# A change to a kernel

A Trainium2 kernel in raw Bass. Each change is traced through the code before it is run; then its result is given, and at the end why.

## The inputs

The reference program's inputs, by name, type and shape:

~~~text
L0_attn_x: float32 [1, 1024, 256]
L0_attn_wq: float32 [256, 256]
L0_attn_wk: float32 [256, 256]
L0_attn_wv: float32 [256, 256]
L0_attn_wo: float32 [256, 256]
L0_ffn_gate_weight: float32 [64, 256]
L0_ffn_w_gate: float32 [64, 256, 96]
L0_ffn_w_up: float32 [64, 256, 96]
L0_ffn_w_down: float32 [64, 96, 256]
~~~

## The kernel

This version passes the check below. Parts that the changes do not touch are left out, as marked.

~~~python
import math
from contextlib import ExitStack
import concourse.bass as bass
from concourse import mybir
F32 = mybir.dt.float32
F32R = mybir.dt.float32r
BF16 = mybir.dt.bfloat16
I32 = mybir.dt.int32
U32 = mybir.dt.uint32
ALU = mybir.AluOpType
ACT = mybir.ActivationFunctionType
AX = mybir.AxisListType
P = 128
N = 1024
D = 256
NT = N // P
DC = D // P
H = 16
DK = D // H
HG = 4
G = H // HG
VW = 32
E = 64
K = 8
I = 96
ROW = 320
EXP, DEST, WGT = D, D + K, D + 2 * K
LROW = D + 3 * K
W_ROW = DC * 2 * I + D
MASKED = -1.0e30
# ... lines 31 to 34 left out
EG = 4
QUADS = E // EG
XT = P // EG
SPARE_TILES = (2,) + 7 * (1,) + 8 * (0,)
SPARES = [(q, s) for q in range(QUADS) for s in range(SPARE_TILES[q])]
CAP = P + XT * max(SPARE_TILES)
RING = 4
NB = 2 * EG
LEFT_QUADS = 16
LEFTS = EG * LEFT_QUADS
Q_ROW = EG * W_ROW + (EG + 1) * LROW
BOUNDED = "the tables are made with first slots clamped to PAIRS and experts to E - 1"
B_BANKS, PV_BANKS, A_BANKS = (0, 1, 2), (3, 4), (5, 6, 7)
T_BANKS, GU_BANKS, DOWN_BANKS, LATE_A_BANKS = (0, 1), (2, 3), (4, 5), (6, 7)
HALF = N // 2
CT = NT // 2
# ... lines 51 to 72 stand in the diff
    return P + XT * SPARE_TILES[q]
def a_units(i):
    width = (i + 1) * P
    return [(0, width)] if width <= 512 else [(0, 512), (512, width - 512)]
def key_tiles(c):
    return list(range((c + 1) * CT))
B_STEPS = [(g, c, kt) for g, c in BLOCKS for kt in key_tiles(c)]
def first_step(m):
    return B_STEPS.index(BLOCKS[m] + (0,))
def last_step(m):
    return first_step(m) + len(key_tiles(BLOCKS[m][1])) - 1
def queries(s):
    g, c, kt = B_STEPS[s]
    return max(kt * P - c * HALF, 0), HALF
def on_diagonal(s):
    g, c, kt = B_STEPS[s]
    return kt >= c * CT
def attention_order():
    stream = []
    for m, (g, c) in enumerate(BLOCKS):
        units = [("max", g, i, j, u) for i in range(c * CT, (c + 1) * CT) for j in range(HG)
                 for u in range(len(a_units(i)))]
        lag = 0 if m == 1 else NEG_LAG
        if m:
# ... lines 97 to 112 stand in the diff
            here += [("sort", 0), ("sort", 1), ("sorted",)]
        if s == WEIGHT_STEP:
            here.append(("weights",))
        if s in TILE_STEPS:
# ... lines 117 to 131 left out
    def steps(first, end):
        for s in range(first, end + LAG):
            extra = others(s)
            if s < end:
# ... lines 136 to 144 stand in the diff
                    if j % 2 == 1 or s == end - 1:
                        order.extend(extra[:1])
                        extra = extra[1:]
                order.extend(extra)
            else:
                order.append(("pv", s - LAG))
# ... lines 151 to 153 left out
    stream, late_stream = stream[:late], stream[late:]
# ... lines 155 to 162 left out
def expert_order(late_stream):
    order = [("begin",), ("T", "tile", 0), ("T", "tile", 1)]
    order += [("T", "spare", i) for i in range(SPARE_TILES[0])]
    for n in range(E + DOWN_LAG):
        q, j = divmod(n, EG)
        if n < E:
            order.append(("GU", n))
        if n + 2 < E:
            order.append(("T", "tile", n + 2))
        if j == 2:
            order += [("T", "spare", i) for i in range(spares_until(q + 1), spares_until(q + 2))]
        if n < E:
            order.append(("hidden", n))
            order += late_stream[:1]
            late_stream = late_stream[1:]
        if n >= DOWN_LAG:
            order.append(("D", "tile", n - DOWN_LAG))
        if j == 1 and q:
            order += [("D", "spare", i) for i in range(spares_until(q - 1), spares_until(q))]
    assert not late_stream
    order.append(("leftovers",))
# ... lines 184 to 187 left out
def build(nc, x, cos, sin, w_in, w_out, w_gu, w_down, out):
    ctx = ExitStack()
    with ctx:
        def sb(name, shape, dt=F32):
            return ctx.enter_context(nc.sbuf_tensor(name, shape, dt))
        def sem(name):
            return ctx.enter_context(nc.semaphore(name))
# ... lines 195 to 201 stand in the diff
        rows = sb("rows", [P, NT, ROW])
# ... lines 203 to 213 stand in the diff
        stats = sb("stats", [P, NT, 6])
        moments = sb("moments", [P, NT, 2])
        rstd = sb("rstd", [P, NT])
# ... lines 217 to 233 stand in the diff
        att = sb("att", [P, NT, D])
        logits = sb("logits", [P, NT, E])
        top_v = sb("top_v", [P, NT, K])
# ... lines 237 to 278 left out
        steps_i = sb("steps_i", [P, 1], I32)
        def part_of(flat, n, width, rows_=P):
# ... lines 281 to 288 stand in the diff
            sizes = {n: d for n, d in zip("abcd", dims)}
            return flat[:, first:first + math.prod(dims)].rearrange(f"p ({names}) -> p {names}", **sizes)
        xgT = region(probs_flat, 0, 2, EG, DC * CAP).rearrange("p o j (c n) -> p o j c n", c=DC)
# ... lines 292 to 305 left out
        def front_sb(name, shape, dt=F32):
            return front.enter_context(nc.sbuf_tensor(name, shape, dt))
        cos_sb = front_sb("cos_sb", [P, NT, DK])
        sin_sb = front_sb("sin_sb", [P, NT, DK])
        w_in_sb = front_sb("w_in_sb", [P, DC, WIN])
# ... lines 311 to 323 stand in the diff
        def spare_rows(i):
            q, s = SPARES[i]
# ... lines 326 to 331 left out
        ps = ctx.enter_context(nc.psum_tensor("ps", [P, 8, 512], F32))
# ... lines 333 to 335 left out
        s_rope_tab = sem("rope_tables_loaded")
        s_const = sem("constants_ready")
# ... lines 338 to 345 stand in the diff
        s_ident = sem("identity_ready")
        s_xn = sem("rows_normalised")
# ... lines 348 to 351 left out
        s_vlog = sem("v_and_logits_out")
# ... lines 353 to 369 stand in the diff
        s_chosen = sem("chosen_ready")
# ... lines 371 to 397 left out
        s_turn = sem("tile_may_be_written")
# ... lines 399 to 405 stand in the diff
        a_no = {unit: n for n, unit in enumerate(a_order)}
        first_expert, last_expert = order.index(("begin",)), order.index(("leftovers",))
        early_units = sum(unit in a_no for unit in order[:first_expert])
# ... lines 409 to 426 left out
        def of_quad(numbers, q):
            if q < 0:
# ... lines 429 to 437 stand in the diff
        block = ctx.enter_context(nc.Block())
        @block.sync
        def _(sp):
            xv = x.rearrange("(t p) d -> t p d", p=P)
            w_in_rows = w_in.rearrange("(c p) n -> p c n", p=P)
            for t in range(NT):
                sp.dma_start(x_sb[:, t, :], xv[t]).then_inc(s_x[t], 16)
                if t == 1:
# ... lines 446 to 520 stand in the diff
                    min_val=0, max_val=PAIRS, skip_runtime_bounds_check_because=BOUNDED)
                return v
            def load_rows(q, v):
# ... lines 524 to 527 left out
                for j in range(EG):
                    sp.dma_start(xg[b][:, j, :], slots[bass.ds(v[2 * j], P), 0:LROW]).then_inc(s_xg[b], 16)
                    for i in range(spares_until(q), spares_until(q + 1)):
                        first = P + XT * SPARES[i][1]
                        sp.dma_start(spare_rows(i)[j * XT:(j + 1) * XT, :],
                                     slots[first:PAIRS + CAP, :][bass.ds(v[2 * j], XT), 0:LROW]).then_inc(s_xg[b], 16)
# ... lines 534 to 544 left out
            def load_quad(q):
                v = quad_values(q)
                load_rows(q, v)
# ... lines 548 to 561 stand in the diff
                    place_negmax(3, 0)
            place_negmax(3, 1)
            def left_loads(s):
                b = QUADS % RING
# ... lines 566 to 568 left out
                sp.wait_ge(s_meta, QUADS - RING + 1)
                if isinstance(s, int):
                    sp.wait_ge(s_dn, of_quad(d_no, QUADS - RING))
# ... lines 572 to 587 left out
            for u in range(NB):
                done = 16 * (E // NB)
# ... lines 590 to 594 left out
            for t in range(NT):
                if t < CT:
                    sp.wait_ge(s_ad, a_no[("out", t)] + 1)
                else:
                    sp.wait_ge(s_added, t - CT + 1)
# ... lines 600 to 602 left out
        def _(pool):
            chained = [0]
            def link(ins):
                chained[0] += 1
                ins.then_inc(s_pchain, 1)
                pool.wait_ge(s_pchain, chained[0])
            link(pool.memset(ident[:, :], 0.0))
            pool.affine_select(out=ident[:, :], in_=ident[:, :], compare_op=ALU.not_equal, fill=1.0, base=0,
                               pattern=[[-1, P]], channel_multiplier=1).then_inc(s_ident, 1)
            pool.memset(zero[:, :], 0.0).then_inc(s_zero, 1)
# ... lines 613 to 636 stand in the diff
                    pool.affine_select(out=mask_qk[:, :], in_=mask_qk[:, :], compare_op=ALU.is_ge, fill=MASKED,
                                       base=HALF - P, pattern=[[-1, HALF]], channel_multiplier=1).then_inc(s_const, 1)
                if n == 4:
                    pool.iota(rows[:, :, DEST:DEST + K], [[K * P, NT], [1, K]], base=0, channel_multiplier=K,
                              allow_small_or_imprecise_dtypes=True).then_inc(s_const, 1)
                    pool.iota(part[:, :], [[0, 1]], base=0, channel_multiplier=1,
                              allow_small_or_imprecise_dtypes=True).then_inc(s_const, 1)
                if n == 6:
                    pool.iota(trash[:, :, 0:EG], [[EG * P, 2], [P, EG]], base=PAIRS, channel_multiplier=1,
                              allow_small_or_imprecise_dtypes=True).then_inc(s_const, 1)
                    pool.iota(trash[:, :, EG], [[P, 2]], base=PAIRS + NB * P, channel_multiplier=1,
                              allow_small_or_imprecise_dtypes=True).then_inc(s_const, 1)
                if n == 6:
                    pool.iota(numbers[:, :], [[1, E]], base=0, channel_multiplier=0,
                              allow_small_or_imprecise_dtypes=True).then_inc(s_const, 1)
                    pool.memset(caps[:, 0:EG], float(cap(0))).then_inc(s_const, 1)
                    wide = EG * sum(n > 0 for n in SPARE_TILES)
                    link(pool.memset(caps[:, EG:wide], float(P + XT)))
                    pool.memset(caps[:, wide:E], float(P)).then_inc(s_const, 1)
# ... lines 656 to 687 stand in the diff
                q, j = divmod(n, EG)
# ... lines 689 to 704 left out
            def left(s):
                for j in range(EG):
                    pool.wait_ge(s_meta, s + QUADS + 1)
                    pool.wait_ge(s_y, s * EG + TILES + j + 1)
                    pool.sem_inc(s_turn, 1)
                    pool.indirect_dma_start(y_all[:, :], bass.IndirectOffsetOnAxis(ap=dst_left[:, j:j + 1], axis=0),
                                            y_sb[:, j, :], None).then_inc(s_wr[j], 16)
            with pool.If(more >= 1):
                left(0)
                with pool.If(more >= 2):
# ... lines 715 to 731 stand in the diff
                               ps[:, t % 2, 0:DC * P].rearrange("p (c n) -> p c n", n=P), ACT.Copy).then_inc(s_xTe, 1)
            def v_out(t):
# ... lines 734 to 753 stand in the diff
                    act.wait_ge(s_pv, s - P_SLOTS + 1)
                lo, hi = queries(s)
                n = s * HG + j
                act.wait_ge(s_bp, n + 1)
                act.activation(probs[:, s % P_SLOTS, j, lo:hi], ps[:, B_BANKS[n % len(B_BANKS)], lo:hi],
                               ACT.Exp, scale=DK ** -0.5).then_inc(s_be, 1)
            def att_out(m):
                act.wait_ge(s_pv, last_step(m) + 1)
                if m >= 2:
                    act.wait_ge(s_ap, a_no[("post", m - 2)] + 1)
                act.activation(att_raw[:, m % 2, :], ps[:, PV_BANKS[m % 2], :], ACT.Copy).then_inc(s_acc, 1)
# ... lines 765 to 830 left out
                elif unit[0] == "D" and unit[1] == "tile":
# ... lines 832 to 852 left out
        def _(pe):
# ... lines 854 to 868 left out
            def project_v(t):
                if t >= 2:
                    pe.wait_ge(s_vlog, t - 1)
                else:
                    pe.wait_ge(s_xTe, NT)
                for c in range(DC):
                    last = pe.matmul(ps[:, t % 2, 0:WIN - 2 * D], xnT[:, c, t * P:(t + 1) * P],
                                     w_in_sb[:, c, 2 * D:WIN], start=(c == 0), stop=(c == DC - 1))
# ... lines 877 to 887 stand in the diff
            pe.wait_ge(s_wqk, 16)
            for t in range(NT):
                if t + 1 < NT:
                    x_transpose(t + 1)
                project(t)
# ... lines 893 to 917 stand in the diff
                if c == 1:
                    pe.wait_ge(s_mx, g + 1)
                else:
                    pe.wait_ge(s_ad, a_no[("max", g, CT - 1, HG - 1, 0)] + 1)
                pe.transpose(bank[0:HG * CT, 0:P], mx[:, g % 2, c, :, :].rearrange("p h i -> p (h i)"),
                             ident[:, :]).then_inc(s_ap, 1)
            def total():
                bank = a_free(("total",))
# ... lines 926 to 931 left out
            def sorted_columns():
                bank = a_free(("sorted",))
# ... lines 934 to 936 left out
            def ranks():
                bank = a_free(("ranks",))
# ... lines 939 to 943 left out
            def scores(s, j):
                g, c, kt = B_STEPS[s]
# ... lines 946 to 968 stand in the diff
                    last = pe.matmul(ps[VW * j:VW * (j + 1), PV_BANKS[m % 2], lo:hi], v_aug[:, kt, g * HG + j, :],
                                     probs[:, s % P_SLOTS, j, lo:hi], start=(kt == 0), stop=True, skip_group_check=True)
                last.then_inc(s_pv, 1)
            def post(m):
                if m == EARLY_BLOCKS - 1:
                    pe.wait_ge(s_y, pe_more * EG + TILES)
                bank = a_free(("post", m))
# ... lines 976 to 979 left out
            def spread_columns():
                bank = a_free(("table",))
# ... lines 982 to 984 left out
            def att_transpose(t):
                bank = a_free(("att", t))
# ... lines 987 to 990 left out
            def out_project(t):
                bank = a_free(("out", t))
# ... lines 993 to 997 left out
            def att_transpose_first():
                bank = a_free(("att_first",))
# ... lines 1000 to 1002 left out
            def project_first(t):
# ... lines 1004 to 1006 left out
                pe.matmul(last_out(t), attT[:, 0, t * P:(t + 1) * P], w_out_sb[:, 0, :], start=True, stop=False,
                          skip_group_check=True)
            def att_transpose_second():
                bank = a_free(("att_second",))
# ... lines 1011 to 1014 left out
            def project_second(t):
                pe.wait_ge(s_ad, a_no[("att_second",)] + 1)
                pe.matmul(last_out(t), attT[:, 1, t * P:(t + 1) * P], w_out_sb[:, 1, :], start=False, stop=True,
                          skip_group_check=True).then_inc(s_last, 1)
# ... lines 1019 to 1037 left out
            def tile_gate_up(n):
# ... lines 1039 to 1041 left out
                ready = max([t_no["tile", n]] + [t_no["spare", i] for i in range(spares_until(q), spares_until(q + 1))])
# ... lines 1043 to 1048 left out
            def tile_down(kind, n):
# ... lines 1050 to 1060 left out
                for j in range(EG):
                    last = pe.matmul(ps[j * XT:(j + 1) * XT, DOWN_BANKS[number % 2], 0:D],
                                     hh[:, (EG * q + j) % NB, P + s * XT:P + (s + 1) * XT],
                                     w_all[q % RING][0:I, j, DC * 2 * I:W_ROW], start=True, stop=True,
                                     skip_group_check=True)
# ... lines 1066 to 1099 left out
        def _(dve):
            chained = [0]
            def link(ins):
# ... lines 1103 to 1109 stand in the diff
                link(dve.bn_aggr(moments[:, t, :], stats[:, t, :]))
                dve.tensor_scalar(var_eps[:, t:t + 1], moments[:, t, 1:2], EPS, None, ALU.add).then_inc(s_var, 1)
            def normalise(t):
                dve.wait_ge(s_rstd, sum(t >= border for border in LN_BATCHES))
                dve.tensor_scalar(rows[:, t, 0:D], x_sb[:, t, :], moments[:, t, 0:1], rstd[:, t:t + 1],
                                  ALU.subtract, ALU.mult).then_inc(s_xn, 1)
            def rotate(t):
                dve.wait_ge(s_proj, t + 1)
                if t >= 2:
                    dve.wait_ge(s_rot, t - 1)
                heads = 2 * D // DK
                qk = ps[:, 2 + t % 2, :].rearrange("p (h c) -> p h c", c=DK)
                def table(tab):
                    return tab[:, t, :].rearrange("p (a c) -> p a c", a=1).to_broadcast([P, heads, DK])
                dve.tensor_tensor(rope_c[:, t % 2, :].rearrange("p (h c) -> p h c", c=DK), qk, table(cos_sb),
                                  ALU.mult).then_inc(s_rope, 1)
# ... lines 1126 to 1136 stand in the diff
                    for first in range(t + 1):
                        normalise(first)
            normalise(LN_BATCHES[1])
            dve.wait_ge(s_rope_tab, 32)
            for t in range(NT):
                rotate(t)
# ... lines 1143 to 1150 stand in the diff
            def choose(t):
                if t == 0:
                    dve.wait_ge(s_vlog, NT)
# ... lines 1154 to 1159 left out
                if t + 1 == NT:
# ... lines 1161 to 1163 left out
                    dve.tensor_tensor(top_d[:, :, :], top_v[:, :, :], top_v[:, :, 0:1].to_broadcast([P, NT, K]),
                                      ALU.subtract).then_inc(s_d, 1)
# ... lines 1166 to 1267 left out
            def tables():
                dve.wait_ge(s_ap, a_no[("table",)] + 1)
                bank = a_bank(("table",))
# ... lines 1271 to 1279 left out
            def use_max(g, i, j, u):
                unit = ("max", g, i, j, u)
                lo, width = a_units(i)[u]
                bank = a_bank(unit)[:, 0:width]
                dve.wait_ge(s_ap, a_no[unit] + 1)
                if lo + width == (i + 1) * P:
                    dve.tensor_tensor_reduce(bank, bank, mask_qk[:, HALF - width:HALF], 1.0, TAKEN, ALU.add, ALU.max,
                                             mx[:, g % 2, i // CT, j, i % CT:i % CT + 1]).then_inc(s_ad, 1)
                else:
                    dve.reduce_max(mx_low[:, g % 2, j, i % CT:i % CT + 1], bank, AX.X).then_inc(s_ad, 1)
# ... lines 1290 to 1292 left out
                                      ALU.max).then_inc(s_mx, 1)
            def use_neg(g, c):
# ... lines 1295 to 1303 stand in the diff
                g, q = BLOCKS[m]
                unit = ("post", m)
                dve.wait_ge(s_ap, a_no[unit] + 1)
                bank = a_bank(unit).rearrange("p (t h c) -> p t h c", h=HG, c=VW)
                link(dve.reciprocal(rec[:, :, :].rearrange("p t (h a) -> p t h a", a=1), bank[:, :, :, DK:DK + 1]))
                dve.tensor_tensor(
# ... lines 1310 to 1312 left out
                    ALU.mult).then_inc(s_att, 1)
                dve.wait_ge(s_att, m + 1)
                dve.sem_inc(s_ad, 1)
# ... lines 1316 to 1341 left out
            def destinations(rows_of, first, count, exp, k):
                here = slice(first, first + count)
# ... lines 1344 to 1352 left out
            def meta(q, k):
                b = q % RING
                count = EG + SPARE_TILES[q]
# ... lines 1356 to 1432 left out
            use = {"choose": choose, "total": use_total, "ranks": use_ranks, "weights": weights, "tiles": tiles,
                   "att": use_att, "out": use_out, "att_first": lambda: use_att_half(0),
                   "att_second": lambda: use_att_half(1), "last": add_last, "table": tables, "max": use_max, "neg": use_neg, "post": use_post,
                   "hidden": tile_hidden, "leftovers": leftovers, "sum": add_results, "sort": sort, "sorted": use_sorted}
# ... lines 1437 to 1465 left out
~~~

## The check

Each version is built for the chip and then run in the instruction-level simulator with its race detector on. The run must end, and the outputs must be finite and agree with the reference within bounds. A version can fail by a data race, a semaphore race, a deadlock, NaN or inf, wrong values, a read of memory that it has not written, or a refusal by the build. The simulator fills memory that was never written with NaN and refuses most reads of bytes that still belong to an earlier tile. The race detector takes semaphore waits and drains, with what follows from them, as order. Queue order serves between TensorE's matmuls and transposes, except in the row-tile case below; on another engine it does not order a compute instruction's write after an earlier compute instruction's read, whatever the distance. It also counts as data races, when nothing orders them, two engines on one PSUM bank and 32-partition quadrant, reads included; two matmuls from different row tiles of one tiling mode into one bank and quadrant; and two Pool instructions in which different Q7 cores both read or both write the same 16 partitions, the cores being counted from each operand's start partition. A wait on an engine's compute instruction covers its earlier compute instructions. Most reads of SBUF or PSUM bytes last written under another tensor's name are refused, padding included.

## Change 1, to the kernel above

~~~diff
--- before.py
+++ after.py
@@ -51,22 +51,18 @@
 BLOCKS = ((0, 0), (1, 0), (2, 0), (0, 1), (1, 1), (2, 1), (3, 0), (3, 1))
 AHEAD = 24
 NEG_LAG = 2
-EARLY_V = 4
 LAG = 2
 DOWN_LAG = 2
 P_SLOTS = 4
-CHOOSE_STEP, RANK_STEP, WEIGHT_STEP, SCATTER_STEP = 1, 9, 10, 11
-SORT_STEP = 12
-SCATTER_UNITS = 84
-TILE_STEPS = (16, 18, 20, 21, 22, 24)
+RANK_STEP, WEIGHT_STEP, SCATTER_STEP, SORT_STEP = 0, 1, 2, 4
+SCATTER_UNITS = 100
+TILE_STEPS = (8, 10, 12, 13, 14, 16)
 EARLY_BLOCKS = 6
 SUM_STEPS = (40, 42, 43, 45, 46, 47, 48, 49)
 NEGMAX_QUADS = (10,)
+SUM_LAG = 2
 LATE_POST_STEP, POST_STEP, OUT_STEP = 38, 43, 45
-STAGE_DMAS = 5
-HEAD_ROWS = 4 * DK
-MAX_ROWS = HEAD_ROWS + 2
-SLOTS = 3
+SLOT_ROWS = VW
 def spares_until(q):
     return sum(SPARE_TILES[:max(q, 0)])
 def cap(q):
@@ -97,16 +93,19 @@
             units.insert(lag, ("neg",) + BLOCKS[m - 1])
         stream += units
     stream.append(("neg",) + BLOCKS[-1])
+    first = stream.index(("neg",) + BLOCKS[0]) + 1
+    for t in range(NT):
+        stream.insert(first + t, ("choose", t))
+    for t in range(NT):
+        stream.insert(3 * t + 2, ("v", t))
     order, taken = [], 0
     def ahead(count):
         nonlocal taken
-        while stream and (taken < count or stream[0][0] == "neg"):
+        while stream and (taken < count or stream[0][0] != "max"):
             order.append(stream.pop(0))
             taken += order[-1][0] == "max"
     def others(s):
         here = []
-        if CHOOSE_STEP <= s < CHOOSE_STEP + NT:
-            here.append(("choose", s - CHOOSE_STEP))
         if s == RANK_STEP:
             here += [("total",), ("ranks",)]
         if s == SORT_STEP:
@@ -136,9 +135,6 @@
                 for j in range(HG):
                     n = s * HG + j
                     ahead(AHEAD + n + min(max(n - 32, 0) // 1, 16))
-                    if n == 0:
-                        for t in range(EARLY_V, NT):
-                            order.insert(3 * (t - EARLY_V) + 2, ("v", t))
                     order.append(("b", s, j))
                     if j == 1 and s >= first + LAG:
                         order.append(("pv", s - LAG))
@@ -195,7 +191,6 @@
         def dram(name, shape, dt=F32):
             return nc.dram_tensor(name, shape, dt).ap()
         WIN = 3 * D + E
-        qk_parts = dram("qk_parts", [2 * D, 2, N])
         slots = dram("slots", [PAIRS + CAP, ROW])
         y_all = dram("y_all", [PAIRS + (NB + 2) * P, D])
         x_sb = sb("x_sb", [P, NT, D])
@@ -203,11 +198,9 @@
         w_out_sb = sb("w_out_sb", [P, DC, D])
         ident = sb("ident", [P, P])
         ones = sb("ones", [P, P])
-        ident_b = sb("ident_b", [P, P], BF16)
         ones_b = sb("ones_b", [P, P], BF16)
         zero_b = sb("zero_b", [P, P], BF16)
         before_b = sb("before_b", [P, P], BF16)
-        mask_kq = sb("mask_kq", [P, P], BF16)
         mask_qk = sb("mask_qk", [P, 512], BF16)
         zero = sb("zero", [P, ROW])
         part = sb("part", [P, 1])
@@ -217,17 +210,12 @@
         var_eps = sb("var_eps", [P, NT])
         minus_half = sb("minus_half", [P, NT])
         v_aug = sb("v_aug", [P, NT, H, VW])
-        qz = [sb("qz0", [P, 2, HG, HALF], F32R)]
-        kz = [sb("kz0", [P, 2, HG, HALF], F32R)]
-        second = ExitStack()
-        qz.append(second.enter_context(nc.sbuf_tensor("qz1", [P, 2, HG, HALF], F32R)))
-        kz.append(second.enter_context(nc.sbuf_tensor("kz1", [P, 2, HG, HALF], F32R)))
-        second.close()
-        ring = [sb("tile_bufs", [P, 2 * 2 * HG * HALF])]
+        qT = sb("qT", [P, G, N])
+        kT = sb("kT", [P, G, N])
+        ring = [sb("tile_bufs", [P, max(RING // 2 * Q_ROW, EG * K * D)])]
         mx = sb("mx", [P, 2, 2, HG, CT])
         mx_low = sb("mx_low", [P, 2, HG, CT])
-        neg_hi = sb("neg_hi", [HG * CT, 2, 2, P], F32R)
-        neg_lo = sb("neg_lo", [HG * CT, 2, 2, P], F32R)
+        neg = sb("neg", [HG * CT, 2, 2, P])
         probs = sb("probs", [P, P_SLOTS, HG, HALF])
         att_raw = sb("att_raw", [P, 2, HALF])
         rec = sb("rec", [P, 4, HG])
@@ -281,8 +269,6 @@
             return flat[0:rows_, n * width:(n + 1) * width]
         att_flat = att[:, :, :].rearrange("p t d -> p (t d)")
         probs_flat = probs[:, :, :, :].rearrange("p a h n -> p (a h n)")
-        part_hi = probs_flat[:, 0:4 * N].rearrange("p (b n) -> p b n", n=N).bitcast(F32R)
-        part_lo = probs_flat[:, 4 * N:8 * N].rearrange("p (b n) -> p b n", n=N).bitcast(F32R)
         attT = rows[:, :, :].rearrange("p t r -> p (t r)")[:, 0:DC * N].rearrange("p (c n) -> p c n", c=DC)
         def region(flat, first, *dims):
             names = " ".join("abcd"[:len(dims)])
@@ -311,13 +297,9 @@
         xnT = front_sb("xnT", [P, DC, N])
         rope_c = front_sb("rope_c", [P, 2, 2 * D])
         rope_s = front_sb("rope_s", [P, 2, 2 * D])
-        qk_rot = front_sb("qk_rot", [P, 2, 2 * D])
+        qk_rot = front_sb("qk_rot", [P, 2, 2 * H, SLOT_ROWS])
         front.close()
-        third = ExitStack()
-        qz.append(third.enter_context(nc.sbuf_tensor("qz2", [P, 2, HG, HALF], F32R)))
-        kz.append(third.enter_context(nc.sbuf_tensor("kz2", [P, 2, HG, HALF], F32R)))
-        third.close()
-        ring.append(sb("tile_bufs_b", [P, 2 * 2 * HG * HALF]))
+        ring.append(sb("tile_bufs_b", [P, max(RING // 2 * Q_ROW, EG * K * D)]))
         quads = [ring[b // 2][:, b % 2 * Q_ROW:(b % 2 + 1) * Q_ROW] for b in range(RING)]
         w_all = [region(q, 0, EG, W_ROW) for q in quads]
         xg = [region(q, EG * W_ROW, EG + 1, LROW) for q in quads]
@@ -338,8 +320,6 @@
         s_pchain = sem("pool_chain")
         s_vchain = sem("vector_chain")
         s_zero = sem("zeros_ready")
-        s_blank = [sem(f"spare_rows_zeroed{b}") for b in range(SLOTS)]
-        s_clear = [sem(f"ones_and_zeros_placed{b}") for b in range(SLOTS)]
         s_zeroed = sem("spare_slots_zeroed")
         s_var = sem("variances_ready")
         s_rstd = sem("rstd_ready")
@@ -353,17 +333,17 @@
         s_rope = sem("rope_products")
         s_rot = sem("qk_rotated")
         s_qkT = sem("qk_transposed")
-        s_hi = sem("hi_ready")
-        s_lo = sem("lo_ready")
-        s_parts = [sem(f"parts_stored{n}") for n in ("_of_first_group", "", "_of_second_half")]
-        s_staged = [[sem(f"heads_staged{b}{c}") for c in range(2)] for b in range(SLOTS)]
+        s_pad = sem("head_rows_padded")
+        s_qT = sem("queries_ready")
+        s_kT = sem("keys_ready")
         s_ap = sem("a_unit_made")
         s_ad = sem("a_unit_used")
         s_mx = sem("maxima_ready")
         s_neg = sem("negmax_ready")
-        s_negd = [[sem(f"negmax_placed{b}{c}") for c in range(2)] for b in range(SLOTS)]
+        s_negd = [sem(f"negmax_placed{m}") for m in range(len(BLOCKS))]
         s_bp = sem("scores_made")
         s_be = sem("probs_ready")
+        s_sel = sem("future_keys_zeroed")
         s_pv = sem("pv_done")
         s_acc = sem("att_out")
         s_att = sem("att_normalised")
@@ -399,7 +379,7 @@
         s_last = sem("last_tiles_projected")
         s_added = sem("last_tiles_added")
         s_out = sem("stored")
-        CONSTS = 14
+        CONSTS = 12
         order = attention_order()
         a_order = [unit for unit in order if unit[0] in ("max", "neg", "total", "ranks", "sorted", "table", "post", "att", "out",
                                                          "att_first", "att_second")]
@@ -429,9 +409,8 @@
                 return 0
             return 1 + max([numbers["tile", n] for n in range(EG * q, EG * (q + 1))]
                            + [numbers["spare", i] for i in range(spares_until(q), spares_until(q + 1))])
-        def head_rows(tile, g, j, tile_no, rows_):
-            c, t = divmod(tile_no, CT)
-            return tile[g % SLOTS][0:rows_, c, j, t * P:(t + 1) * P]
+        def head(tile, g, j, first, width):
+            return tile[j * SLOT_ROWS:(j + 1) * SLOT_ROWS, g, first:first + width]
         assert [a_no["att_first",] - a_no["out", t] for t in (CT - 2, CT - 1)] == [2, 1]
         def last_out(t):
             return ps[:, out_banks[t - CT], 0:D]
@@ -446,75 +425,17 @@
                     sp.dma_start(w_in_sb[:, :, 0:2 * D], w_in_rows[:, :, 0:2 * D]).then_inc(s_wqk, 16)
             sp.dma_start(w_in_sb[:, :, 2 * D:WIN], w_in_rows[:, :, 2 * D:WIN]).then_inc(s_w, 16)
             sp.dma_start(w_out_sb[:, :, :], w_out.rearrange("(c p) n -> p c n", p=P)).then_inc(s_w, 16)
-            def clear_max_rows(b):
-                sp.dma_start(qz[b][HEAD_ROWS:MAX_ROWS].bitcast(F32).rearrange("p c h (a n) -> p (c h a) n", n=2 * P),
-                             zero[HEAD_ROWS:MAX_ROWS, 0:2 * P].rearrange("p (a n) -> p a n", a=1)
-                             .to_broadcast([2, HG * CT, 2 * P])).then_inc(s_clear[b], 16)
-            def set_ones(b):
-                sp.wait_ge(s_blank[b], 2)
-                sp.dma_start(kz[b][HEAD_ROWS:MAX_ROWS].bitcast(F32).rearrange("p c h (a n) -> p (c h a) n", n=P),
-                             ones[HEAD_ROWS:MAX_ROWS, :].rearrange("p (a n) -> p a n", a=1)
-                             .to_broadcast([2, HG * NT, P])).then_inc(s_clear[b], 16)
             def zero_spare_slots():
                 for r in range(0, CAP, XT):
                     sp.dma_start(slots[PAIRS + r:PAIRS + r + XT, :], zero[0:XT, :]).then_inc(s_zeroed, 16)
-            def store_parts(c, p0, p1, b0, step, done):
-                n = slice(c * HALF, (c + 1) * HALF)
-                for w, (tile, ready) in enumerate(((part_hi, s_hi), (part_lo, s_lo))):
-                    sp.wait_ge(ready, (c + 1) * CT)
-                    sp.dma_start(qk_parts[:, w, n].rearrange("(b p) n -> p b n", p=P)[p0:p1, b0::step],
-                                 tile[p0:p1, b0::step, n].bitcast(F32)).then_inc(done, 16)
-            def stage_k(g, c):
-                f, n = D + g * HG * DK, slice(c * HALF, (c + 1) * HALF)
-                parts = qk_parts[f:f + HG * DK, :, n]
-                for r, step, src in ((0, 1, parts), (32, 2, parts[:, 1:2]), (33, 2, parts[:, 0:1])):
-                    sp.dma_start(kz[g % SLOTS][r:r // 32 * 32 + 32:step, c, :, :].bitcast(F32),
-                                 src.rearrange("(j f) w n -> (f w) j n", j=HG)).then_inc(s_staged[g % SLOTS][c], 16)
-            def stage_q(g, c):
-                f, n = g * HG * DK, slice(c * HALF, (c + 1) * HALF)
-                for r in (0, 32):
-                    sp.dma_start(qz[g % SLOTS][r:r + 2 * DK, c, :, :].bitcast(F32),
-                                 qk_parts[f:f + HG * DK, :, n].rearrange("(j f) w n -> (f w) j n", j=HG),
-                                 ).then_inc(s_staged[g % SLOTS][c], 16)
-            def stage(g, c):
-                stage_k(g, c)
-                stage_q(g, c)
             def place_negmax(g, c):
                 sp.wait_ge(s_neg, BLOCKS.index((g, c)) + 1)
-                sp.wait_ge(s_clear[g % SLOTS], 16 * (1 + g // SLOTS))
-                for r, src in ((HEAD_ROWS, neg_hi), (HEAD_ROWS + 1, neg_lo)):
-                    sp.dma_start(qz[g % SLOTS][r:r + 1, c, :, :].bitcast(F32).rearrange("o h (i q) -> o (h i) q", q=P),
-                                 src[:, g % 2, c, :].bitcast(F32)).then_inc(s_negd[g % SLOTS][c], 16)
-            sp.wait_ge(s_zero, 2)
-            store_parts(0, 0, HEAD_ROWS, 0, 2, s_parts[0])
-            sp.wait_ge(s_parts[0], 32)
-            stage(0, 0)
-            set_ones(0)
-            store_parts(0, HEAD_ROWS, P, 0, 2, s_parts[1])
-            store_parts(0, 0, P, 1, 2, s_parts[1])
-            sp.wait_ge(s_parts[1], 64)
-            stage(1, 0)
-            store_parts(1, 0, P, 0, 1, s_parts[2])
-            set_ones(1)
-            place_negmax(0, 0)
-            sp.wait_ge(s_parts[2], 32)
-            stage(0, 1)
-            sp.wait_ge(s_vlog, NT)
-            sp.wait_ge(s_rot, NT)
-            set_ones(2)
-            stage(2, 0)
-            place_negmax(1, 0)
-            stage(1, 1)
-            stage(2, 1)
-            place_negmax(2, 0)
+                sp.dma_start(qT[DK::SLOT_ROWS, g, c * HALF:(c + 1) * HALF],
+                             neg[:, g % 2, c, :]).then_inc(s_negd[BLOCKS.index((g, c))], 16)
+            sp.wait_ge(s_zero, 1)
             zero_spare_slots()
-            place_negmax(0, 1)
-            place_negmax(1, 1)
-            sp.wait_ge(s_bp, HG * (last_step(BLOCKS.index((0, 1))) + 1))
-            clear_max_rows(0)
-            stage(3, 0)
-            stage(3, 1)
-            place_negmax(2, 1)
+            for g, c in BLOCKS[:EARLY_BLOCKS]:
+                place_negmax(g, c)
             def quad_values(q):
                 _, v = nc.values_load_multi_w_load_instructions(
                     main_row[0:1, 2 * q * EG:2 * (q + 1) * EG], engines=[mybir.EngineType.SP],
@@ -548,14 +469,17 @@
                 load_weights(q, v)
             sp.wait_ge(s_table, 2)
             more = sp.value_load(steps_i[0:1, 0:1], min_val=0, max_val=LEFT_QUADS)
-            sp.wait_ge(s_bp, HG * (last_step(BLOCKS.index((1, 1))) + 1))
-            for q in range(2):
+            for q in range(RING):
+                if q == RING // 2:
+                    sp.wait_ge(s_vlog, NT)
+                    sp.wait_ge(s_qkT, NT)
                 load_weights(q, quad_values(q))
             sp.wait_ge(s_zeroed, 16 * (CAP // XT))
             sp.wait_ge(s_scat, 16 * NT * K)
-            for q in range(2):
+            for q in range(RING):
                 load_rows(q, quad_values(q))
-            sp.wait_ge(s_bp, HG * (last_step(BLOCKS.index((2, 1))) + 1))
+            for q in range(RING, QUADS):
+                load_quad(q)
             for q in range(2, QUADS):
                 load_quad(q)
                 if q == NEGMAX_QUADS[0]:
@@ -613,24 +537,19 @@
             pool.memset(ones[:, :], 1.0).then_inc(s_zero, 1)
             link(pool.memset(minus_half[:, :], -0.5))
             pool.memset(rows[:, :, LROW:ROW], 0.0).then_inc(s_zero, 1)
+            link(pool.memset(qk_rot[:, :, :, DK:SLOT_ROWS], 0.0))
+            pool.memset(qk_rot[:, :, H:2 * H, DK:DK + 1], 1.0).then_inc(s_pad, 1)
             for lo, hi in zip(LN_BATCHES, LN_BATCHES[1:]):
                 pool.wait_ge(s_var, hi)
                 pool.tensor_tensor(rstd[:, lo:hi], var_eps[:, lo:hi], minus_half[:, lo:hi], ALU.pow).then_inc(s_rstd, 1)
             pool.wait_ge(s_rstd, len(LN_BATCHES) - 1)
             def constants(n):
                 if n == 0:
-                    link(pool.memset(ident_b[:, :], 0.0))
-                    pool.affine_select(out=ident_b[:, :], in_=ident_b[:, :], compare_op=ALU.not_equal, fill=1.0, base=0,
-                                       pattern=[[-1, P]], channel_multiplier=1).then_inc(s_const, 1)
                     pool.memset(ones_b[:, :], 1.0).then_inc(s_const, 1)
                     pool.memset(zero_b[:, :], 0.0).then_inc(s_const, 1)
                 if n == 1:
                     link(pool.memset(before_b[:, :], 1.0))
                     pool.affine_select(out=before_b[:, :], in_=before_b[:, :], compare_op=ALU.is_gt, fill=0.0, base=0,
-                                       pattern=[[1, P]], channel_multiplier=-1).then_inc(s_const, 1)
-                if n == 2:
-                    link(pool.memset(mask_kq[:, :], 0.0))
-                    pool.affine_select(out=mask_kq[:, :], in_=mask_kq[:, :], compare_op=ALU.is_ge, fill=MASKED, base=0,
                                        pattern=[[1, P]], channel_multiplier=-1).then_inc(s_const, 1)
                 if n == 3:
                     link(pool.memset(mask_qk[:, :], 0.0))
@@ -656,32 +575,38 @@
                 if n == 5:
                     link(pool.memset(v_aug[:, :, :, DK:VW], 0.0))
                     pool.memset(v_aug[:, :, :, DK:DK + 1], 1.0).then_inc(s_const, 1)
+            def by_head(flat):
+                return flat.rearrange("p (h c) -> p h c", c=DK)
             for t in range(NT):
                 pool.wait_ge(s_rope, 3 * (t + 1))
                 if t >= 2:
                     pool.wait_ge(s_qkT, t - 1)
-                pool.tensor_tensor(qk_rot[:, t % 2, :], rope_c[:, t % 2, :], rope_s[:, t % 2, :],
+                pool.tensor_tensor(qk_rot[:, t % 2, :, 0:DK], by_head(rope_c[:, t % 2, :]), by_head(rope_s[:, t % 2, :]),
                                    ALU.add).then_inc(s_rot, 1)
                 constants(t)
-            pool.wait_ge(s_rot, NT)
-            pool.wait_ge(s_const, CONSTS)
-            for b in range(1, SLOTS):
-                if b == SLOTS - 1:
-                    pool.wait_ge(s_vlog, NT)
-                    pool.wait_ge(s_qkT, NT)
-                for tile in (qz, kz):
-                    link(pool.memset(tile[b][HEAD_ROWS:P].bitcast(F32), 0.0))
-                    pool.sem_inc(s_blank[b], 1)
             def scatter(t, k):
                 pool.indirect_dma_start(slots[:, :], bass.IndirectOffsetOnAxis(ap=slot_i[:, t, k:k + 1], axis=0),
                                         rows[:, t, :], None).then_inc(s_scat, 16)
+            def select(s):
+                lo, hi = queries(s)
+                diagonal = probs[:, s % P_SLOTS, :, lo:lo + P]
+                pool.wait_ge(s_be, HG * (s + 1))
+                pool.affine_select(out=diagonal, in_=diagonal, compare_op=ALU.is_ge, fill=0.0, base=0,
+                                   pattern=[[0, HG], [1, P]], channel_multiplier=-1).then_inc(s_sel, 1)
             pairs = [(t, k) for t in range(NT) for k in range(K)]
+            for s in range(SCATTER_STEP):
+                select(s)
             pool.wait_ge(s_route, 1)
             pool.wait_ge(s_zero, 3)
             pool.wait_ge(s_sloti, 1)
-            for n, (t, k) in enumerate(pairs):
-                pool.wait_ge(s_be, HG * SCATTER_STEP + 1 + SCATTER_UNITS * n // len(pairs))
-                scatter(t, k)
+            units = [HG * SCATTER_STEP + 1 + SCATTER_UNITS * n // len(pairs) for n in range(len(pairs))]
+            for s in range(SCATTER_STEP, first_step(EARLY_BLOCKS)):
+                for n in range(HG * s + 1, HG * s + HG + 1):
+                    for t, k in pairs[units.index(n):units.index(n) + units.count(n)] if n in units else []:
+                        pool.wait_ge(s_be, n)
+                        scatter(t, k)
+                if on_diagonal(s):
+                    select(s)
             pool.wait_ge(s_table, 2)
             more = pool.value_load(steps_i[0:1, 0:1], min_val=0, max_val=LEFT_QUADS)
             def write(n):
@@ -715,17 +640,22 @@
                     with pool.Fori(1, LEFT_QUADS) as s:
                         with pool.If(s < more):
                             left(s)
-            for t in range(NT):
+            def add_residual(t):
                 pool.wait_ge(s_sum, t + 1)
                 pool.tensor_tensor(x_sb[:, t, :], x_sb[:, t, :], y_in[t][:, 0, :], ALU.add).then_inc(s_xy, 1)
+            added = 0
+            for s in range(first_step(EARLY_BLOCKS), len(B_STEPS)):
+                while added < NT and SUM_STEPS[added] <= s - SUM_LAG:
+                    add_residual(added)
+                    added += 1
+                if on_diagonal(s):
+                    select(s)
+            for t in range(added, NT):
+                add_residual(t)
         @block.scalar
         def _(act):
             act.dma_start(cos_sb[:, :, :], cos).then_inc(s_rope_tab, 16)
             act.dma_start(sin_sb[:, :, :], sin).then_inc(s_rope_tab, 16)
-            act.wait_ge(s_zero, 1)
-            act.activation(qz[0][HEAD_ROWS:P].rearrange("p c h n -> p (c h n)"),
-                           zero[HEAD_ROWS:P, 0:1].to_broadcast([P - HEAD_ROWS, 2 * HG * HALF]),
-                           ACT.Copy).then_inc(s_blank[0], 1)
             def xT_out(t):
                 act.wait_ge(s_xT, t + 1)
                 act.activation(xnT[:, :, t * P:(t + 1) * P],
@@ -734,20 +664,18 @@
                 act.wait_ge(s_projv, t + 1)
                 act.activation(v_aug[:, t, :, 0:DK], ps[:, t % 2, 0:D].rearrange("p (h c) -> p h c", c=DK), ACT.Copy)
                 act.activation(logits[:, t, :], ps[:, t % 2, D:D + E], ACT.Copy).then_inc(s_vlog, 1)
-            def hi_out(t):
+            def q_out(t):
                 act.wait_ge(s_qkT, t + 1)
-                act.activation(part_hi[:, :, t * P:(t + 1) * P], ps[:, 6 + t % 2, :].rearrange("p (b n) -> p b n", n=P),
-                               ACT.Copy).then_inc(s_hi, 1)
+                act.activation(qT[:, :, t * P:(t + 1) * P], ps[:, 4 + t % 2, :].rearrange("p (g n) -> p g n", n=P),
+                               ACT.Copy).then_inc(s_qT, 1)
             xT_out(0)
             for t in range(NT):
                 if t + 1 < NT:
                     xT_out(t + 1)
                 if t >= 1:
-                    hi_out(t - 1)
-            v_out(0)
-            v_out(1)
-            hi_out(NT - 1)
-            for t in range(2, NT):
+                    q_out(t - 1)
+            q_out(NT - 1)
+            for t in range(NT):
                 v_out(t)
             def exps(s, j):
                 if s >= P_SLOTS and j == 0:
@@ -877,11 +805,14 @@
                 last.then_inc(s_projv, 1)
             def qk_transpose(t):
                 pe.wait_ge(s_rot, t + 1)
+                if t == 0:
+                    pe.wait_ge(s_pad, 1)
                 if t >= 2:
-                    pe.wait_ge(s_lo, t - 1)
-                for b in range(4):
-                    last = pe.transpose(ps[:, 6 + t % 2, b * P:(b + 1) * P], qk_rot[:, t % 2, b * P:(b + 1) * P],
-                                        ident[:, :])
+                    pe.wait_ge(s_qT, t - 1)
+                    pe.wait_ge(s_kT, t - 1)
+                for g in range(2 * G):
+                    last = pe.transpose(ps[:, 4 + 2 * (g // G) + t % 2, g % G * P:(g % G + 1) * P],
+                                        qk_rot[:, t % 2, g * HG:(g + 1) * HG, :].rearrange("p h c -> p (h c)"), ident[:, :])
                 last.then_inc(s_qkT, 1)
             pe.wait_ge(s_ident, 1)
             x_transpose(0)
@@ -893,25 +824,18 @@
                 if t >= 1:
                     qk_transpose(t - 1)
             pe.wait_ge(s_w, 32)
-            project_v(0)
-            project_v(1)
             qk_transpose(NT - 1)
-            for t in range(2, EARLY_V):
-                project_v(t)
             pe.wait_ge(s_const, CONSTS)
-            pe.wait_ge(s_lo, NT)
+            pe.wait_ge(s_qT, NT)
+            pe.wait_ge(s_kT, NT)
             def a_free(unit):
                 if a_before[a_no[unit]] >= 0:
                     pe.wait_ge(s_ad, a_before[a_no[unit]] + 1)
                 return a_bank(unit)
             def max_scores(g, i, j, u):
                 lo, width = a_units(i)[u]
-                if (i % CT, j, u) == (0, 0, 0):
-                    pe.wait_ge(s_staged[g % SLOTS][i // CT], 16 * STAGE_DMAS * (g // SLOTS + 1))
-                    pe.wait_ge(s_blank[g % SLOTS], 2)
-                    pe.wait_ge(s_clear[g % SLOTS], 16 * (1 + g // SLOTS))
                 bank = a_free(("max", g, i, j, u))
-                pe.matmul(bank[:, 0:width], head_rows(qz, g, j, i, P), kz[g % SLOTS][0:P, lo // HALF, j, 0:width],
+                pe.matmul(bank[:, 0:width], head(qT, g, j, i * P, P), head(kT, g, j, lo, width),
                           start=True, stop=True).then_inc(s_ap, 1)
             def neg_transpose(g, c):
                 bank = a_free(("neg", g, c))
@@ -946,23 +870,22 @@
                 lo, hi = queries(s)
                 n = s * HG + j
                 if j == 0 and kt == 0:
-                    pe.wait_ge(s_negd[g % SLOTS][c], 32 * (g // SLOTS + 1))
+                    pe.wait_ge(s_negd[BLOCKS.index((g, c))], 16)
                 if n == 0:
                     pe.wait_ge(s_vlog, NT)
                 if n >= len(B_BANKS):
                     pe.wait_ge(s_be, n - len(B_BANKS) + 1)
                 bank = ps[:, B_BANKS[n % len(B_BANKS)], :]
-                last = pe.matmul(bank[:, lo:hi], head_rows(kz, g, j, kt, P), qz[g % SLOTS][0:P, c, j, lo:hi],
+                last = pe.matmul(bank[:, lo:hi], head(kT, g, j, kt * P, P), head(qT, g, j, c * HALF + lo, hi - lo),
                                  start=True, stop=True, skip_group_check=True)
-                if on_diagonal(s):
-                    last = pe.matmul(bank[:, lo:lo + P], ident_b[:, :], mask_kq[:, :], start=False, stop=True,
-                                     skip_group_check=True)
                 last.then_inc(s_bp, 1)
             def pv(s):
                 g, c, kt = B_STEPS[s]
                 m = BLOCKS.index((g, c))
                 lo, hi = queries(s)
                 pe.wait_ge(s_be, HG * (s + 1))
+                if on_diagonal(s):
+                    pe.wait_ge(s_sel, sum(on_diagonal(r) for r in range(s + 1)))
                 if kt == 0 and m >= 2:
                     pe.wait_ge(s_acc, m - 1)
                 for j in range(HG):
@@ -1103,7 +1026,6 @@
                 chained[0] += 1
                 ins.then_inc(s_vchain, 1)
                 dve.wait_ge(s_vchain, chained[0])
-            dve.memset(kz[0][HEAD_ROWS:P].bitcast(F32), 0.0).then_inc(s_blank[0], 1)
             def measure(t):
                 dve.wait_ge(s_x[t], 16)
                 link(dve.bn_stats(stats[:, t, :], x_sb[:, t, :]))
@@ -1126,11 +1048,10 @@
                 for odd in range(2):
                     dve.tensor_tensor(rope_s[:, t % 2, :].rearrange("p (h c) -> p h c", c=DK)[:, :, odd::2],
                                       qk[:, :, 1 - odd::2], table(sin_sb)[:, :, odd::2], ALU.mult).then_inc(s_rope, 1)
-            def lo_out(t):
-                dve.wait_ge(s_hi, t + 1)
-                n = slice(t * P, (t + 1) * P)
-                dve.tensor_tensor(part_lo[:, :, n], ps[:, 6 + t % 2, :].rearrange("p (b n) -> p b n", n=P),
-                                  part_hi[:, :, n].bitcast(F32), ALU.subtract).then_inc(s_lo, 1)
+            def k_out(t):
+                dve.wait_ge(s_qkT, t + 1)
+                dve.tensor_copy(kT[:, :, t * P:(t + 1) * P],
+                                ps[:, 6 + t % 2, :].rearrange("p (g n) -> p g n", n=P)).then_inc(s_kT, 1)
             for t in range(NT):
                 measure(t)
                 if t == LN_BATCHES[1] - 1:
@@ -1143,8 +1064,8 @@
                 if t + LN_BATCHES[1] + 1 < NT:
                     normalise(t + LN_BATCHES[1] + 1)
                 if t >= 1:
-                    lo_out(t - 1)
-            lo_out(NT - 1)
+                    k_out(t - 1)
+            k_out(NT - 1)
             dve.wait_ge(s_const, CONSTS)
             def top(t):
                 dve.max(top_v[:, t, :], logits[:, t, :]).then_inc(s_top, 1)
@@ -1295,9 +1216,7 @@
                 unit = ("neg", g, c)
                 dve.wait_ge(s_ap, a_no[unit] + 1)
                 bank = a_bank(unit)[0:HG * CT, 0:P]
-                link(dve.tensor_scalar(neg_hi[:, g % 2, c, :], bank, -1.0, None, ALU.mult))
-                dve.scalar_tensor_tensor(neg_lo[:, g % 2, c, :], bank, -1.0, neg_hi[:, g % 2, c, :].bitcast(F32),
-                                         ALU.mult, ALU.subtract).then_inc(s_neg, 1)
+                dve.tensor_scalar(neg[:, g % 2, c, :], bank, -1.0, None, ALU.mult).then_inc(s_neg, 1)
                 dve.wait_ge(s_neg, BLOCKS.index((g, c)) + 1)
                 dve.sem_inc(s_ad, 1)
             def use_post(m):
~~~

### Trace

**Step 1. Hunks in order.**
- Constants: RANK/WEIGHT/SCATTER/SORT steps become 0, 1, 2, 4. SCATTER_UNITS is 100, TILE_STEPS move, and SUM_LAG and SLOT_ROWS = 32 are added.
- attention_order: "choose" and "v" units move into the stream, and `ahead` pops every unit that is not "max".
- Storage: qz/kz, part_hi/lo, qk_parts, ident_b, mask_kq and neg_hi/lo go. qT, kT, neg and a padded qk_rot come. ring[0] and ring[1] are sized by max(RING // 2 * Q_ROW, EG * K * D).
- Semaphores: s_pad, s_qT, s_kT, s_sel and per-block s_negd are added. CONSTS is 12.
- SP: staging is removed and negmax is placed straight into qT. Quad loads change to range(RING), and a loop over range(RING, QUADS) is added.
- Pool: padding memsets, `select`, interleaved scatters and interleaved residual adds.
- ACT: q_out. PE: 32-row head matmuls, and banks 4 to 7 for transposes. DVE: k_out and a single neg.

**Step 2. Order lists.** Does "choose" come after all "v" units and before "ranks"? Block 0 has 16 max units, so neg (0,0) is at index 16 and the chooses take 17 to 24. The v inserts at 2, 5, ..., 23 put 8 v units among the 16 maxima, all before the neg. `ahead(24)` at n = 0 pops all of them, so choose 0 to 7 precede `("total",), ("ranks",)` at step 0. `dve.wait_ge(s_vlog, NT)` sits behind v units that PE has already issued. No cycle appears.

**Step 3. Sizes.** W_ROW = 640, LROW = 280 and Q_ROW = 2560 + 1400 = 3960. Two quads are 7920 floats, so the maximum is 8192, the old size. The front now holds 128 + 128 + 1664 + 2048 + 1024 + 1024 + 2048 = 8064 floats, under the 8192 of tile_bufs_b. qT and kT at 4096 floats each replace qz0 and kz0 at the same size. Space does not grow.

**Step 4. Front reuse.** tile_bufs_b lies over w_in_sb, xnT and qk_rot. SP reaches q = 2 only after `sp.wait_ge(s_vlog, NT)` and `sp.wait_ge(s_qkT, NT)`. The first covers project_v's reads, and the second covers the transposes, which themselves waited for s_rot and so for the rope products. Ordered.

**Step 5. Padding and transposes.** The memset of columns 16 to 31 is linked before the memset of ones on k heads, which increments s_pad. PE waits for it at t = 0. For t = 0, g = 0 to 3 go to bank 4 and g = 4 to 7 to bank 6; for t = 1 they use 5 and 7. At t = 2 the waits s_qT >= 1 and s_kT >= 1 free the banks. ACT reads only 4/5 and DVE only 6/7. Before max units, PE waits both to 8. Clean.

**Step 6. Negmax.** The destination partitions are 16, 48, 80, 112 by 512 columns, and the source is 16 by 128; both are 2048 elements in head-major order. Row 16 of qT is zero during the maxima, and s_neg follows the maxima of that block. Does DVE overwrite neg before its DMA has read it? neg (2,0) reuses the bytes of (0,0), but its transpose comes after about 50 maxima, while score 0 is issued at 24 and waits `s_negd[0]` >= 16. DVE's wait on s_ap for that later transpose therefore carries the DMA's completion. For (2,1) over (0,1), score 48 comes with 88 maxima taken and the neg only after 144. Held by those positions.

**Step 7. Row tiles.** Heads use row tiles 0, 32, 64 and 96. Scores n, n+1 and n+2 use separate B banks, and n+3 waits for the exp of n. Max units wait in a_free. Thus no two row tiles are in one bank together.

**Step 8. Constants and Pool.** Dropping ident_b and mask_kq takes 14 to 12. The first s_zero increment is `zero`, so SP's wait of 1 suffices. select(0) and select(1) precede the wait for s_route, which DVE reaches around steps 0 and 1 without needing pv. Scatter units run from 9 to 8 + 1 + 98 = 107, inside 4 * 36 = 144. pv waits the diagonal count on s_sel, and exp of step s + 4 waits s_pv, so probs slots are safe. In the late phase, at s = 44 Pool needs sums scheduled up to step 42, before pv(44) in DVE's order. No cycle is seen in printed lines.

**Step 9. Quad loads.** The new SP code is, in order:
- `for q in range(RING): ... load_weights(q, quad_values(q))`
- `for q in range(RING): load_rows(q, quad_values(q))`
- `for q in range(RING, QUADS): load_quad(q)`
- then the unchanged `for q in range(2, QUADS): load_quad(q)` with `if q == NEGMAX_QUADS[0]: place_negmax(3, 0)`.

Is the last loop a second load? QUADS = 64 / 4 = 16 and RING = 4. The first loops load 0 to 3 and the third loads 4 to 15, so every quad is loaded once already. The unchanged loop then issues quads 2 to 15 again, into buffers 2, 3, 0, 1, and so on.

**Step 10. What the repeat meets.** Buffer 2 held quads 2, 6, 10, then 14. Reaching quad 15 needs at most the release of quad 11, as the ring has four buffers. SP then runs load_quad(2). The waits in the rows loader and weights loader are left out. By number, a wait on the tenant q - RING is -2 here, and `of_quad` returns 0 for q < 0, so such a wait holds nothing. The printed DMA `sp.dma_start(xg[b][:, j, :], ...)` with b = 2 writes bytes that quad 14's tile transposes have yet to read. No printed wait orders it after those reads. The Trainium skill's DMA page says two DMAs through the same engine are not ordered, so even quad 14's own load into xg[2] is unordered against this write.

**Step 11. Follow-on.** Quads 3, 4 and 5 repeat the conflict with 15, 12 and 13. A wait by number for quad 4 names quad 0, long satisfied. s_xg[2] also collects further increments while PE waits for quad 14's count, so different increments could meet that wait; the data conflict sits in the same instructions. place_negmax(3, 0) moves behind quad 15's first load. Its reader comes after the experts, so this delay alone forms no cycle.

**Step 12. Weighing.** The attention rewrite holds on the printed lines. The duplicated quad loop overwrites live ring buffers without a wait on their present tenants, on every schedule. The forecast is a data race on the ring buffer at the repeated load of quad 2, with a semaphore race as the nearest alternative and wrong values behind both.

Verdict before the run: it fails with a data race (chance of passing: 4 in 100).

### Result

The version failed with a data race.

~~~text
RaceCondition: Single-core race (core 0)
WRITE(tile_bufs_b) without proper synchronization with prior op WRITE(tile_bufs_b) that updates tile_rows2 to 336, but this WRITE only waited on tile_rows2 >= 320. Both are SDMA packets (numbered per (queue, engine) ring, over the whole run, in the order their producers registered them): prior is packets on HWDGE queue of SP (qSPDynamicHW) engines 0,1,2,3,4,5,6,7,8,9,10,11,12,13,14,15 (#187 on engine 0); current is packets on HWDGE queue of SP (qSPDynamicHW) engines 0,1,2,3,4,5,6,7,8,9,10,11,12,13,14,15 (#203 on engine 0): same ring (engine 0), but no packet from #187 up to (not including) #20 [cut]
Prior Instruction I-1275 :  SP DMACopy out=[dt.float32@tile_bufs_b_set+2560:[[8192, 128], [1, 280]], R64[SP_bcreg0_lo:SP_bcreg0_hi]] in=[dt.float32@slots_set:R[SP_tmp_1273][[320, 128], [1, 280]], R64[SP_bcreg0_lo:SP_bcreg0_hi]] queue=qSPDynamicHW mode=Copy oob_is_err=True cce_op=AluOpType.bypass single_packet=False ant_dge_precooked=True  update:S[tile_rows2]+=16
Current Instruction I-1393 :  SP DMACopy out=[dt.float32@tile_bufs_b_set+2560:[[8192, 128], [1, 280]], R64[SP_bcreg0_lo:SP_bcreg0_hi]] in=[dt.float32@slots_set:R[SP_tmp_1391][[320, 128], [1, 280]], R64[SP_bcreg0_lo:SP_bcreg0_hi]] queue=qSPDynamicHW mode=Copy oob_is_err=True cce_op=AluOpType.bypass single_packet=False ant_dge_precooked=True  update:S[tile_rows2]+=16
~~~

## Trying a fix

Steps 9 to 11 found this. I-1275 is quad 14's first row load, raising tile_rows2 from 320 to 336; I-1393 is the repeated quad 2, which waited only for 320. Each quad needs one load, so the second loop must go, with its negmax branch kept in the first.

~~~diff
--- before.py
+++ after.py
@@ -480,6 +480,4 @@
                 load_rows(q, quad_values(q))
             for q in range(RING, QUADS):
-                load_quad(q)
-            for q in range(2, QUADS):
                 load_quad(q)
                 if q == NEGMAX_QUADS[0]:
~~~

Quads 0 to 3 are loaded up front and 4 to 15 once each, so buffer 2 ends at 384 with quad 14. place_negmax(3, 0) returns to its place after quad 10; its neg unit stands early, after 162 maxima, so no cycle arises. CONSTS recounts to 12. The main risk is a fault later in the run, in the rewritten late attention or left-out lines, that this race hid. Chance of passing: 77 in 100.

The patched version passed the check.

The pass confirms that the repeated loads were the fault and that no second fault stood behind them in the simulator; the patched version was not run on a chip. The patch cures the fault: it adds no wait and gives up no overlap and no part of the change, since quads 4 to 15 are still loaded once each. The code that results is the older loop with its start moved from 2 to `RING`.

## Why change 1 failed

The deciding rule, which the Trainium skill's DMA page gives, is that a shared queue or ring does not order two DMA writes; a wait for the first one's completion does. Before the change, the same loop followed loads of quads 0 and 1 only, so each reuse of a buffer had its own predecessor to wait for. A chip would be harmed: quad 2's rows can replace quad 14's before they are used (not run).

The trace in hindsight. The forecast of a data race was right. Steps 9 and 10 decided it, and both hold: first the duplicate range, then the overwrite of buffer 2. Step 10 put the unread transposes first and quad 14's "own load" second; the message names the second pair. Its remark on the release waits rested on left-out lines, and the count in the message fits it. The semaphore race of step 11 was not reported. The pass of the patched version, which keeps the whole attention rewrite and lacks only the repeated loads, bears out in the simulator what steps 2 to 8 conclude.

To carry over. When the preload of a ring buffer is widened and a new refill loop is added, list the full sequence of tile numbers loaded and check that each appears once. A release wait numbered by `q - RING` protects only the expected predecessor, not whatever a repeated pass finds in the buffer.
